# A change to a kernel

A Trainium2 kernel in raw Bass. Each change is traced through the code before it is run; then its result is given, and at the end why.

## The inputs

From the reference program:

~~~python
kernel_name = 'mk_audio_tower_d1_tok_audfeat256_r4_fa98e5'
~~~

The reference program's inputs, by name, type and shape:

~~~text
x: float32 [32, 1, 10240]
L0_tok_conv0_w: float32 [128, 1, 10]
L0_tok_conv0_b: float32 [128]
L0_tok_conv1_w: float32 [128, 128, 8]
L0_tok_conv1_b: float32 [128]
L0_tok_conv2_w: float32 [128, 128, 4]
L0_tok_conv2_b: float32 [128]
L0_tok_conv3_w: float32 [128, 128, 4]
L0_tok_conv3_b: float32 [128]
L0_tok_n0_w: float32 [128]
L0_tok_n0_b: float32 [128]
L0_tok_n1_w: float32 [128]
L0_tok_n1_b: float32 [128]
L0_tok_n2_w: float32 [128]
L0_tok_n2_b: float32 [128]
L0_tok_n3_w: float32 [128]
L0_tok_n3_b: float32 [128]
L0_tok_n4_w: float32 [128]
L0_tok_n4_b: float32 [128]
L0_tok_mlp_w1: float32 [128, 512]
L0_tok_mlp_b1: float32 [512]
L0_tok_mlp_w2: float32 [512, 512]
L0_tok_mlp_b2: float32 [512]
L0_tok_mlp_w3: float32 [512, 1]
L0_tok_mlp_b3: float32 [1]
L0_attn_x_mix: float32 [6, 64]
L0_attn_W_r: float32 [64, 64]
L0_attn_W_k: float32 [64, 64]
L0_attn_W_v: float32 [64, 64]
L0_attn_W_o: float32 [64, 64]
L0_attn_A_w: float32 [64, 64]
L0_attn_B_w: float32 [64, 64]
L0_attn_b_w: float32 [64]
L0_attn_A_a: float32 [64, 64]
L0_attn_B_a: float32 [64, 64]
L0_attn_b_a: float32 [64]
L0_attn_A_g: float32 [64, 128]
L0_attn_B_g: float32 [128, 64]
L0_attn_k_k: float32 [64]
L0_attn_k_a: float32 [64]
L0_attn_r_k: float32 [64]
L0_attn_gn_w: float32 [64]
L0_attn_gn_b: float32 [64]
L0_ffn_Wq_pk: float32 [64, 512]
L0_ffn_pk_keys: float32 [2, 64, 8, 32]
L0_ffn_Wq: float32 [64, 512]
L0_ffn_keys_table: float32 [32768, 64]
L0_ffn_values_table: float32 [32768, 64]
L0_ffn_Wo: float32 [512, 64]
~~~

## The kernel

This version passes the check below. Parts that the changes do not touch are left out, as marked.

~~~python
import math
import concourse.bass as bass
from concourse import mybir
from contextlib import ExitStack
F32 = mybir.dt.float32
U32 = mybir.dt.uint32
BF16 = mybir.dt.bfloat16
ALU = mybir.AluOpType
ACT = mybir.ActivationFunctionType
AX = mybir.AxisListType
BATCH = 32
WAVE = 10240
C = 128
P = 128
# ... lines 15 to 17 left out
PH = T0 // T1
WIN = S0 * (PH - 1) + K0
MLP = 512
MC = MLP // P
HEADS = 8
NKEY = 64
TOPK = 16
HALF = HEADS // 2
# ... lines 26 to 35 stand in the diff
NCAND = sum((b - a) * n for a, b, n in RECTS)
EARLY_RECTS = [(0, 1, 8), (1, 2, 4), (2, 4, 2), (4, 8, 1)]
NEARLY = sum((b - a) * n for a, b, n in EARLY_RECTS)
RECT_AT = [sum((b - a) * n for a, b, n in RECTS[:k]) for k in range(len(RECTS))]
CODE = 8192.0
LEVELS = 6
# ... lines 42 to 48 stand in the diff
LN_SCALE = 2.0 ** 30
LOWEST = -3.0e38
FUTURE = 1.0e30
CONST = {}
# ... lines 53 to 58 left out
NCONST = _at
CONST_FIRST = CONST["upto"][0]
STACK = {"r": (0, 64, 0), "k": (64, 64, 2), "w": (128, 64, 1), "a": (192, 64, 4), "v": (256, 64, 3), "g": (320, 128, 5)}
NSTACK = 448
def constants():
# ... lines 64 to 66 left out
    def put(name, a):
        at, n = CONST[name]
# ... lines 69 to 87 left out
    put("merge_t", np.concatenate(merges, 1))
    put("future", FUTURE * (t > s))
    return out
# ... lines 91 to 97 stand in the diff
    with ctx:
        def sb(name, shape, dt=F32):
            return ctx.enter_context(nc.sbuf_tensor(name, shape, dt))
        def sem(name):
            return ctx.enter_context(nc.semaphore(name))
        cst = sb("cst", [P, NCONST])
        def const(name, a=0, b=None, rows=P):
            at, n = CONST[name]
            return cst[0:rows, at + a:at + (n if b is None else b)]
# ... lines 107 to 194 left out
        fin = sb("fin", [P, HEADS, TOPK])
        finp = sb("finp", [P, HEADS, TOPK], U32)
        early = sb("early", [P, HEADS, NEARLY])
        place = sb("place", [P, HEADS, TOPK])
        pick = sb("pick", [P, NKEY * TOPK])
# ... lines 200 to 224 stand in the diff
        neg = sb("neg", [P, P])
# ... lines 226 to 231 left out
        bank = [ctx.enter_context(nc.psum_tensor(f"bank{i}", [P, 512], F32)) for i in range(8)]
        conv_bank, var_bank = bank[0], bank[1]
        mx, my = bank[2], bank[3]
        head_bank, pair_bank, acc_bank = bank[4], (bank[5], bank[6]), bank[7]
        score_ps, kvt_ps, q_ps = head_bank[:, 0:P], head_bank[:, P:2 * P], head_bank[0:D, 2 * P:3 * P]
# ... lines 237 to 240 left out
        s_loaded_3 = sem("s_loaded_3")
# ... lines 242 to 273 left out
        s_route = sem("s_route")
        s_second = sem("s_second")
# ... lines 276 to 282 stand in the diff
        s_d_w = sem("s_d_w")
        s_d_sum = sem("s_d_sum")
        s_kvd = sem("s_kvd")
# ... lines 286 to 292 stand in the diff
        s_q = sem("s_q")
        s_kv = sem("s_kv")
        s_score = sem("s_score")
# ... lines 296 to 306 left out
        def wait_apart(eng, sem, value):
            eng.wait_ge(sem, value)
            if not isinstance(value, int):
                eng.sem_inc(s_waited, 1)
# ... lines 311 to 328 left out
        R = {k: n for n, k in enumerate((
# ... lines 330 to 336 left out
        NROUTE, NSECOND = len(R), len(R2)
# ... lines 338 to 341 left out
            return [(f"k{n}", (6.8, 2, 1, 0.5)[n - 1]), (f"s{n}", 0.7), (f"w{n}", 1.0), (f"x{n}", 1.2), (f"y{n}", 0.8), (f"h{n}", 0.8)]
# ... lines 343 to 356 stand in the diff
                  + [("z1p", 1.6), ("z1", 2.4), ("z2p", 3.5), ("z2b", 0.8), ("z2", 0.9), ("z3", 0.8), ("imp_t", 1.0), ("imp", 0.5), ("cums", 1.0),
# ... lines 358 to 368 left out
        M_HOPS = MIX_HOPS + choose_hops(2) + [("w_next", 0.8)]
# ... lines 370 to 407 stand in the diff
                     for stage, names, ats, (start, end) in segments for k, (at, name) in enumerate(zip(ats, names))]
            return [(stage, name) for _, stage, _, name in sorted(order)]
        names = lambda hops: [n for n, _ in hops]
# ... lines 411 to 417 stand in the diff
            def step(tb, mb, prev, cur, t=(0.0, 1.0), m=(0.0, 1.0), r=(0.0, 1.0)):
                segments = []
                for stage, n, span in ((0, tb, t), (1, mb, m), (2, cur, r)):
                    if n is not None:
                        segments.append((stage, HOPS[stage], AT[stage], span))
                for stage in (3, 4, 5):
                    before, now = HOPS[stage]
                    if prev is not None:
                        segments.append((stage, before, AT[stage][:len(before)], (0.0, 1.0)))
                    if cur is not None:
                        segments.append((stage, now, AT[stage][len(before):], (0.0, 1.0)))
                of = lambda program, *n: program(*n) if n[-1] is not None else iter(())
                shares = [of(tokenizer, tb), of(mixer, mb), of(second, cur), dense(prev, cur), sums(prev, cur), scores(prev, cur)]
                nxt = [next(g, None) for g in shares]
                for stage, name in merged(segments):
                    if nxt[stage] == name:
                        nxt[stage] = next(shares[stage], None)
                assert nxt == [None] * 6, nxt
            step(0, None, None, None)
            step(1, 0, None, None, t=(0.5, 1.15), m=(0.0, 1.0))
            step(2, 1, None, 0)
            for b in range(1, BATCH - 2):
                step(b + 2, b + 1, b - 1, b)
            step(None, BATCH - 1, BATCH - 3, BATCH - 2)
            step(None, None, BATCH - 2, BATCH - 1)
            step(None, None, BATCH - 1, None)
        def in_turn(count, late, unit, first, last):
            def both(prev, cur):
                if prev is not None:
                    for u in range(count - late, count):
                        yield from unit(prev, u)
                    yield from last(prev)
                if cur is not None:
                    yield from first(cur)
                    for u in range(count - late):
                        yield from unit(cur, u)
# ... lines 454 to 461 stand in the diff
                 (mlp2[:, :, :], mw2.rearrange("(k p) n -> p k n", p=P)),
                 (mlp3[:, :], mw3.broadcast_to([P, MLP])), (mlpb[:, 0:MC], mb1), (mlpb2[:, :], mb2.broadcast_to([P, MLP])),
                 (mlpb[:, MC:], mb3.broadcast_to([P, 1])),
                 (proj[0:D, :], stack), (proj[D:P, :], stack),
                 (lora_w[:, :], bw), (lora_a[:, :], ba), (lora_g[:, :], bg), (v64[:, :], vec64),
# ... lines 467 to 474 stand in the diff
        def _(sp):
# ... lines 476 to 492 left out
            for dst, src in LOADS_3:
                sp.dma_start(dst, src).then_inc(s_loaded_3, 16)
# ... lines 495 to 506 left out
        def _(pool):
# ... lines 508 to 510 left out
            def gathers(b):
# ... lines 512 to 521 stand in the diff
                                                ).then_inc(s_got[g], 16)
# ... lines 523 to 525 left out
        def _(pe):
            mm, tr = nc.tensor.matmul, nc.tensor.transpose
            pe.wait_ge(s_loaded_0, FIRST)
            mm(mx[:, 0:4], const("center"), chan[:, 0:4], start=True, stop=True).then_inc(s_bias_ps, 1)
            pe.wait_ge(s_conv0_ready, 1)
            def routing_weights():
                pe.wait_ge(s_loaded_2, REST)
                for n in range(2 * HEADS):
                    h, p = n // 2, n % 2
                    at = (p * HEADS + h) * D
# ... lines 536 to 538 left out
            def variance(b, n):
                pe.wait_ge(s_sq, b * 4 + n + 1)
                mm(var_bank[:, 0:LEN[n]], const("ones"), square[:, 0:LEN[n]], start=True, stop=True).then_inc(s_var, 1)
            def tokenizer(b):
                for r in range(PH):
# ... lines 544 to 553 left out
                    mm(var_bank[:, :], const("ones"), square[:, :], start=True, stop=True).then_inc(s_var0, 1)
# ... lines 555 to 581 left out
                mm(var_bank[:, P:2 * P], h3[:, :], const("center"), start=True, stop=True).then_inc(s_feat_ps, 1)
# ... lines 583 to 587 left out
                mm(var_bank[:, 3:4], const("ones"), imp[:, 1:2], start=True, stop=True).then_inc(s_cums, 1)
# ... lines 589 to 593 left out
            def mixer(b):
# ... lines 595 to 599 left out
                mm(mx[D:P, 0:P], ln[:, :], const("shift_diff"), start=True, stop=True).then_inc(s_mpe, 1)
                yield "proj"
                act("xd")
                for n, k in enumerate("rkwa"):
                    at, w, _ = STACK[k]
                    mm(my[0:D, n * P:(n + 1) * P], proj[:, at:at + w], xd[:, :], start=True, stop=True)
                at, w, _ = STACK["g"]
                mm(mx[:, P:2 * P], proj[:, at:at + w], xd[:, :], start=True, stop=True)
                at, w, _ = STACK["v"]
                mm(mx[:, 2 * P:2 * P + D], xd[:, :], proj[:, at:at + w], start=True, stop=True).then_inc(s_mpe, 1)
# ... lines 610 to 616 left out
                mm(my[0:D, 384:512], const("ones", 0, D, rows=D), kks[:, :], start=True, stop=True).then_inc(s_mpe, 1)
# ... lines 618 to 649 left out
                tr(my[0:D, 256:384], og[:, 1, :], const("ident")).then_inc(s_mpe, 1)
# ... lines 651 to 655 left out
                tr(mx[0:D, 0:P], ln[:, :], const("ident")).then_inc(s_mpe, 1)
                yield "sims"
                act("x2")
                if isinstance(b, int) and b == 0:
                    pe.wait_ge(s_route_w, 1)
                rw = route_w[:, :, :, :].rearrange("p h s k -> p (h s k)")
                mm(my[:, :], x2[:, b % 2, :], rw[:, 0:512], start=True, stop=True)
# ... lines 663 to 676 stand in the diff
                    last.then_inc(s_d_ps, 1)
# ... lines 678 to 725 stand in the diff
                if h < NG:
# ... lines 727 to 733 stand in the diff
                yield f"l{p}"
                pe.wait_ge(s_exp, n + 1)
                tr(prob_ps, ex[:, :], const("ident")).then_inc(s_prob_ps, 1)
# ... lines 737 to 739 left out
            pipeline(pe, tokenizer, mixer, nothing, dense, nothing, in_turn(HEADS, SCORES_LATE, head, nothing, nothing))
        @block.scalar
        def _(act):
            a = nc.scalar.activation
            exp_and_ln = lambda: nc.scalar.preload_act_table_set("natural_log_exp_and_others")
# ... lines 745 to 750 stand in the diff
                    a(square[:, :], conv_bank[:, :], ACT.Square, bias=cbias[:, 0:1]).then_inc(s_sq0, 1)
                    yield f"e{r}"
                    act.wait_ge(s_var0, b * 4 + r + 1)
                    a(rstd[:, :], var_bank[:, :], ACT.Ln, scale=1.0 / (C - 1), bias=eps[:, 0:1]).then_inc(s_log0, 1)
                    act.wait_ge(s_log0, b * 4 + r + 1)
                    a(rstd[:, :], rstd[:, :], ACT.Exp, scale=-0.5).then_inc(s_rstd0, 1)
# ... lines 757 to 759 left out
                    a(h0[:, r, u:u + T1], normed[:, :], ACT.Relu, scale=chan[:, 4:5], bias=chan[:, 9:10]).then_inc(s_h0, 1)
# ... lines 761 to 777 left out
                a(feat[:, :], var_bank[:, P:2 * P], ACT.Copy).then_inc(s_feat, 1)
                yield "imp_t"
                act.wait_ge(s_z3, b + 1)
                a(imp[:, 0:1], z3[:, :], ACT.Tanh, scale=0.5, bias=half_b3[:, :]).then_inc(s_imp_t, 1)
                exp_and_ln()
                yield from norm(b, 3, tok[:, :])
            def norm(b, n, dst):
# ... lines 785 to 790 left out
                a(rstd[:, 0:w], var_bank[:, 0:w], ACT.Ln, scale=1.0 / (C - 1), bias=eps[:, 0:1]).then_inc(s_log, 1)
                act.wait_ge(s_log, b * 4 + n + 1)
                a(rstd[:, 0:w], rstd[:, 0:w], ACT.Exp, scale=-0.5).then_inc(s_rstd, 1)
# ... lines 794 to 797 left out
                a(dst, normed[:, 0:w], ACT.Relu, scale=chan[:, 5 + n:6 + n], bias=chan[:, 10 + n:11 + n]).then_inc(s_h, 1)
            def mixer(b):
# ... lines 800 to 807 left out
                a(mrstd[:, :], mlog[:, :], ACT.Exp, scale=-0.5).then_inc(s_mact, 1)
                yield "xd_t"
                mpe("xd")
                a(xd[:, :], mx[:, 0:P], ACT.Copy).then_inc(s_mact, 1)
# ... lines 812 to 814 left out
                a(lin_a[:, :], my[0:D, 3 * P:4 * P], ACT.Copy).then_inc(s_mact, 1)
                a(sig_g[:, :], mx[:, P:2 * P], ACT.Tanh, scale=0.5).then_inc(s_mact, 1)
# ... lines 817 to 819 left out
                a(sig_wa[:, 0, :], mx[0:D, 0:P], ACT.Tanh, scale=0.5, bias=v64h[:, 0:1]).then_inc(s_mact, 1)
                a(sig_wa[:, 1, :], mx[0:D, 320:448], ACT.Tanh, scale=0.5, bias=v64h[:, 1:2]).then_inc(s_mact, 1)
                a(gate[:, :], mx[:, 448:512], ACT.Copy).then_inc(s_mact, 1)
# ... lines 823 to 825 left out
                a(dec_up[:, :], cdec[:, :], ACT.Exp, scale=DECAY, bias=mid[:, 0:1]).then_inc(s_mact, 1)
                a(dec_dn[:, :], cdec[:, 1:P + 1], ACT.Exp, scale=-DECAY, bias=mid[:, 1:2]).then_inc(s_mact, 1)
                yield "nrm"
                dve("nmax")
                a(kklog[:, :], kkn[:, :], ACT.Ln, scale=LN_SCALE).then_inc(s_mact, 1)
                own("nlog")
                a(kkn[:, :], kklog[:, :], ACT.Exp, scale=-0.5, bias=eps[0:D, 2:3]).then_inc(s_mact, 1)
# ... lines 833 to 836 left out
                a(mrstd[:, :], mlog[:, :], ACT.Exp, scale=-0.5).then_inc(s_mact, 1)
                yield "og_tc"
                mpe("og_t")
                a(og_t[:, :], my[0:D, 256:384], ACT.Copy).then_inc(s_mact, 1)
# ... lines 841 to 844 left out
                a(mrstd[:, :], mlog[:, :], ACT.Exp, scale=-0.5).then_inc(s_mact, 1)
                yield "x2c"
                mpe("x2")
                if b > 1:
                    act.wait_ge(s_q_ps, (b - 1) * HEADS)
                a(x2[:, b % 2, :], mx[0:D, 0:P], ACT.Copy).then_inc(s_mact, 1)
# ... lines 851 to 853 left out
                if later:
                    act.wait_ge(s_route, (b - 1) * NROUTE + R["idx"])
                a(sm[:, 0:512], my[:, :], ACT.Copy).then_inc(s_simcp, 1)
                if later:
                    act.wait_ge(s_d_ps, b)
                a(sm[:, 512:1024], mx[:, :], ACT.Copy).then_inc(s_simcp, 1)
                yield "e"
                act.wait_ge(s_route, b * NROUTE + R["shift"])
                a(fexp[:, 0:HALF, :], fexp[:, 0:HALF, :], ACT.Exp).then_inc(s_fexp, 1)
            def second(b):
                yield "e"
                act.wait_ge(s_second, b * NSECOND + R2["shift"])
                a(fexp[:, HALF:HEADS, :], fexp[:, HALF:HEADS, :], ACT.Exp).then_inc(s_fexp2, 1)
                yield "lnf"
                act.wait_ge(s_second, b * NSECOND + R2["fsum"])
# ... lines 869 to 917 stand in the diff
                if h < NG:
                    a(kvt[:, :], kvt_ps, ACT.Copy).then_inc(s_kv, 1)
                yield f"j{p}"
                act.wait_ge(s_neg, n + 1)
                if not isinstance(b, int) or n > 0:
                    act.wait_ge(s_y, n)
                a(vw[:, :], vw_ps, ACT.Copy).then_inc(s_vw, 1)
                a(ex[:, :], neg[:, :], ACT.Exp, scale=-1.0, bias=nmax[:, :], accum_out=esum[:, :]).then_inc(s_exp, 1)
                yield f"m{p}"
                act.wait_ge(s_prob_ps, n + 1)
                a(prob_t[:, :], prob_ps, ACT.Copy).then_inc(s_prob_t, 1)
# ... lines 929 to 931 left out
        def _(vec):
            v = nc.vector
            tt, ts, stt, cp = v.tensor_tensor, v.tensor_scalar, v.scalar_tensor_tensor, v.tensor_copy
# ... lines 935 to 966 left out
            def copy_routing_weights():
# ... lines 968 to 970 left out
                cp(rw[:, 512:1024], pair_bank[1][0:D, :]).then_inc(s_route_w, 1)
# ... lines 972 to 981 left out
            def tokenizer(b):
# ... lines 983 to 996 left out
                cp(h0[:, 3, T1:T1 + 1], h0[:, 3, T1 - 1:T1]).then_inc(s_pad, 1)
                if isinstance(b, int) and b == 0:
                    rest_of_setup()
                for n, (h, w) in enumerate(((h1, T1), (h2, T2))):
# ... lines 1001 to 1004 left out
                    cp(h[:, w + 1:w + 2], h[:, w - 1:w]).then_inc(s_pad, 1)
# ... lines 1006 to 1008 left out
                tt(z2[:, :], conv_bank[:, :], mlpb2[:, :], ALU.add).then_inc(s_z2b, 1)
# ... lines 1010 to 1022 left out
                ts(ramp[:, 0, 0:D], const("neg_iota"), cums[:, 0:1], 0.0, ALU.add, ALU.max).then_inc(s_ramp, 1)
                ts(ramp[:, 1, 0:D], const("neg_iota"), cums[:, 1:2], 0.0, ALU.add, ALU.max).then_inc(s_ramp, 1)
                vec.wait_ge(s_ramp, b * 6 + 4)
                tt(dramp[:, :], ramp[:, 0, :], ramp[:, 1, :], ALU.subtract).then_inc(s_ramp, 1)
                vec.wait_ge(s_ramp, b * 6 + 5)
                tt(wmat[:, :], dramp[:, 0:D], dramp[:, 1:D + 1], ALU.subtract).then_inc(s_ramp, 1)
# ... lines 1029 to 1031 left out
            def mixer(b):
                def step(key, ins):
                    ins.then_inc(s_mdve, 1)
                    wait = wait_apart if "stats" in key or key in HOP_ENDS else type(vec).wait_ge
                    wait(vec, s_mdve, b * NV + V[key])
# ... lines 1037 to 1125 left out
                step("ln2", ts(ln[:, :], res[:, b % 2, :], mv[:, 0:1], mrstd[:, :], ALU.subtract, ALU.mult))
# ... lines 1127 to 1133 stand in the diff
                yield "r0"
                wait_apart(vec, s_simcp, simcp)
                lists = [(h, k) for h in range(HALF * part, HALF * part + HALF) for k in range(2)]
                rest = lambda h: (sims_d, DENSE.index(h)) if h in DENSE else (sims, h)
# ... lines 1138 to 1144 left out
                for h, k in lists:
                    dst, at = rest(h)
# ... lines 1147 to 1149 left out
                for h, k in lists:
                    dst, at = rest(h)
# ... lines 1152 to 1154 left out
                for h, k in lists:
                    dst, at = rest(h)
                    last = v.max_index(topi[:, h, k, 8:16], top[:, 0, h, k, 8:16], dst[:, at, k, :])
                step("idx", last)
            def choose(first, end, gathered, step):
# ... lines 1160 to 1199 left out
                at = 0
# ... lines 1201 to 1226 left out
            def route(b):
                def step(key, ins):
                    ins.then_inc(s_route, 1)
                    wait_apart(vec, s_route, b * NROUTE + R[key])
                yield from top16(0, step, b * 2 + 1)
                yield from choose(0, HALF, HALF, step)
                yield "rows"
                rows_to_gpsimd(b, 0, HALF)
                yield "w_next"
# ... lines 1236 to 1242 stand in the diff
                    wait_apart(vec, s_second, b * NSECOND + R2[key])
                ds = slice(NG, HEADS)
                yield from top16(1, step, b * 2 + 2)
                yield from choose(HALF, HEADS, NG, step)
# ... lines 1247 to 1263 left out
                for i in range(ND):
                    for k in range(2):
                        full = [P, NKEY // 2, TOPK]
                        yield f"o{i}{2 * k}"
                        for half in range(2):
                            a, z = half * NKEY // 2, (half + 1) * NKEY // 2
                            last = tt(apart[:, a:z, :], misses[:, i, k, :].unsqueeze(1).broadcast_to(full),
                                      const("key_code", a, z).unsqueeze(2).broadcast_to(full), ALU.add)
# ... lines 1272 to 1274 left out
                yield "w2"
# ... lines 1276 to 1284 stand in the diff
                for i, h in enumerate(DENSE):
                    last = ts(sims[:, h, 0, :], sims[:, h, 0, :], fin[:, h, 0:1], lnf[:, i:i + 1], ALU.subtract, ALU.subtract)
# ... lines 1287 to 1301 stand in the diff
                return iter(())
            def head(b, p):
# ... lines 1304 to 1307 left out
                wait_apart(vec, s_score, n + 1)
# ... lines 1309 to 1319 left out
                vec.wait_ge(s_y, n + 1)
# ... lines 1321 to 1335 stand in the diff
    import numpy as np
    import concourse.bacc as bacc
    from concourse.bass_utils import run_bass_kernel_spmd
# ... lines 1339 to 1341 left out
    at = S0 * PH * np.arange(T1)[None, :] + np.arange(WIN)[:, None]
# ... lines 1343 to 1367 left out
~~~

## The check

Each version is built for the chip and then run in the instruction-level simulator with its race detector on. The run must end, and the outputs must be finite and agree with the reference within bounds. A version can fail by a data race, a semaphore race, a deadlock, NaN or inf, wrong values, a read of memory that it has not written, or a refusal by the build. The simulator fills memory that was never written with NaN and refuses most reads of bytes that still belong to an earlier tile. The race detector takes semaphore waits and drains, with what follows from them, as order. Queue order serves between TensorE's matmuls and transposes, except in the row-tile case below; on another engine it does not order a compute instruction's write after an earlier compute instruction's read, whatever the distance. It also counts as data races, when nothing orders them, two engines on one PSUM bank and 32-partition quadrant, reads included; two matmuls from different row tiles of one tiling mode into one bank and quadrant; and two Pool instructions in which different Q7 cores both read or both write the same 16 partitions, the cores being counted from each operand's start partition. A wait on an engine's compute instruction covers its earlier compute instructions. Most reads of SBUF or PSUM bytes last written under another tensor's name are refused, padding included.

## Change 1, to the kernel above

~~~diff
--- before.py
+++ after.py
@@ -26,10 +26,8 @@
 DENSE = (6, 7)
 ND = len(DENSE)
 NG = HEADS - ND
-ORDER = (0, 1, 2, 3, 6, 4, 5, 7)
 CHUNKS = NKEY * NKEY // P
-GROUPS = CHUNKS // 2
-DIAG = (0, 1, 2, 3, 4, 5)
+UNITS = CHUNKS
 LORA = 64
 DECAY = -0.6065306597126334
 RECTS = [(0, 1, 16), (1, 2, 8), (2, 4, 5), (4, 8, 3), (8, 16, 1)]
@@ -42,7 +40,8 @@
 SUMS_LATE = 2
 SCORES_LATE = 5
 DENSE_LATE = 14
-NGB = 3
+NGB = 4
+NDG = 2
 EPS = 1e-5
 GN_EPS = D * 1e-5
 NORM_MIN = 1e-12
@@ -91,7 +90,8 @@
 def key_pairs():
     import numpy as np
     k, row = np.arange(P)[:, None], np.arange(NKEY * NKEY)[None, :]
-    return ((k == row % NKEY) | (k - NKEY == row // NKEY)).astype(np.float32)
+    pairs = ((k == row % NKEY) | (k - NKEY == row // NKEY)).astype(np.float32)
+    return np.ascontiguousarray(pairs.reshape(P, P, CHUNKS).transpose(0, 2, 1)).reshape(P, -1)
 def tower(nc, x, consts, pairs, w0, w1, w2, w3, cvec, mw1, mw2, mw3, mb1, mb2, mb3, stack, mix, bw, ba, bg, vec64,
           wo_attn, gn, wqpk, keys, wq, table, wo_ffn, out):
     ctx = ExitStack()
@@ -200,25 +200,25 @@
         rowf = sb("rowf", [P, HEADS, TOPK])
         fexp = sb("fexp", [P, HEADS, TOPK])
         fsum = sb("fsum", [P, HEADS])
-        w_next = sb("w_next", [P, HALF, TOPK])
         sims_d = sb("sims_d", [P, ND, 2, NKEY])
         chosen = sb("chosen", [P, ND, NCAND])
         misses = sb("misses", [P, ND, 2, TOPK])
         depth = sb("depth", [P, ND, TOPK])
         dist = sb("dist", [P, ND, 2, NKEY])
         lnf = sb("lnf", [P, ND])
-        d_in = sb("d_in", [P, ND, P])
-        d_rank = sb("d_rank", [P, ND, P], BF16)
-        sel_rank = sb("sel_rank", [P, CHUNKS, P], BF16)
+        d_top = sb("d_top", [P, 2, ND, P], BF16)
+        d_mid = sb("d_mid", [P, ND, P], BF16)
+        d_low = sb("d_low", [P, ND, P], BF16)
+        d_rem = sb("d_rem", [P, ND * P])
+        sel = sb("sel", [P, CHUNKS, P], BF16)
         tab = sb("tab", [P, ND, CHUNKS, P])
-        sel = sb("sel", [P, CHUNKS, P])
         d_exp = sb("d_exp", [P, 2, 2, P])
         d_w = sb("d_w", [P, 2, 2, P])
         kvd = sb("kvd", [P, ND, P])
         rows = sb("rows", [P, HEADS * TOPK], U32)
-        weight = sb("weight", [P, HEADS, TOPK])
+        weight = sb("weight", [P, 2, NG, TOPK])
         got = sb("got", [P, NGB, TOPK, P])
-        diag = sb("diag", [P, TOPK, P])
+        diag = sb("diag", [P, NDG, TOPK, P])
         qt = sb("qt", [D, P])
         kvt = sb("kvt", [P, P])
         vw = sb("vw", [P, D])
@@ -276,7 +276,11 @@
         s_lnf = sem("s_lnf")
         s_fexp2 = sem("s_fexp2")
         s_weight2 = sem("s_weight2")
+        s_sel = sem("s_sel")
         s_d_ps = sem("s_d_ps")
+        s_d_top = sem("s_d_top")
+        s_d_rem = sem("s_d_rem")
+        s_d_mid = sem("s_d_mid")
         s_d_in = sem("s_d_in")
         s_pairs = sem("s_pairs")
         s_d_exp = sem("s_d_exp")
@@ -286,7 +290,6 @@
         s_simcp = sem("s_simcp")
         s_fexp = sem("s_fexp")
         s_rows = sem("s_rows")
-        s_weight = sem("s_weight")
         s_got = [sem(f"s_got{i}") for i in range(NGB)]
         s_scaled = sem("s_scaled")
         s_q_ps = sem("s_q_ps")
@@ -343,14 +346,14 @@
         def level(lv):
             return [(f"p{lv}", 0.7), (f"pc{lv}", 0.5), (f"t{lv}", 1.0), (f"tc{lv}", 0.6)]
         def head_hops(p):
-            return [(f"d{p}", 5.0 if ORDER[p] in DIAG else 1.2), (f"f{p}", 0.8), (f"g{p}", 1.5), (f"i{p}", 0.8),
+            return [(f"d{p}", 5.0 if p < NG else 1.2), (f"f{p}", 0.8), (f"g{p}", 1.5), (f"i{p}", 0.8),
                     (f"j{p}", 1.2), (f"l{p}", 1.0), (f"k{p}", 0.3), (f"m{p}", 0.6), (f"y{p}", 1.0), (f"z{p}", 0.5)]
         def sum_hops(h):
             return [(f"a{h}{k}", 1.5) for k in range(0, TOPK, SCALES)]
         def group_hops(u):
-            last = u == ND * GROUPS - 1
+            last = u == UNITS - 1
             return ([(f"p{u + 1}", 1.2)] if not last else []) + (
-                [(f"v{u - 1}", 0.9)] if u else []) + ([(f"k{u - 1}", 0.4)] if u and u % GROUPS == 0 else []) + (
+                [(f"v{u - 1}", 0.9)] if u else []) + (
                 [(f"x{u}", 0.6), (f"w{u}", 0.8)]) + ([(f"v{u}", 0.9), (f"k{u}", 0.4)] if last else [])
         T_HOPS = (quarter(0) + quarter(1) + quarter(2) + quarter(3)
                   + [("pad0", 0.6)] + layer(1) + [("pad1", 0.5)] + layer(2) + [("pad2", 0.5)] + layer(3)
@@ -370,38 +373,16 @@
         SECOND_HOPS = (choose_hops(1) + [("repd", 0.5), ("depth", 1.2), ("codes", 0.5)]
                        + [(f"o{i}{k}", t) for i in range(ND) for k, t in ((0, 1.2), (1, 1.2), (2, 1.2), (3, 1.2))]
                        + [("w2", 0.8), ("lnf", 0.5), ("sh", 0.4)])
-        DENSE_HOPS = [("dt", 1.4), ("dc", 0.8), ("p0", 1.2)] + [x for u in range(ND * GROUPS) for x in group_hops(u)]
-        DENSE_CUT = len(DENSE_HOPS) - sum(len(group_hops(u)) for u in range(ND * GROUPS - DENSE_LATE, ND * GROUPS))
+        DENSE_HOPS = ([("dt", 1.4), ("dc", 0.8), ("dr", 0.5), ("dm", 0.5), ("dl", 0.5), ("p0", 1.2)]
+                      + [x for u in range(UNITS) for x in group_hops(u)])
+        DENSE_CUT = len(DENSE_HOPS) - sum(len(group_hops(u)) for u in range(UNITS - DENSE_LATE, UNITS))
         AT = (
-            (
-                0, 12, 24, 36, 48, 60, 72, 94, 123, 159, 169, 181, 183, 205, 207, 229, 263, 306, 316, 333, 337, 354,
-                359, 378, 386, 388, 436, 465, 475, 499, 511, 516, 528, 547, 576, 578, 600, 602, 619, 627, 643, 646,
-                663, 675, 713, 718, 752, 781, 839, 884, 887, 892, 925, 928, 947, 957, 961, 969, 981, 986, 993),
-            (
-                2, 14, 27, 39, 51, 63, 92, 130, 145, 176, 186, 202, 227, 241, 246, 258, 260, 296, 318, 323, 349,
-                357, 366, 369, 383, 393, 405, 431, 448, 453, 472, 487, 494, 501, 504, 506, 513, 523, 525, 530, 533,
-                542, 545, 564, 566, 581, 583, 588, 590, 593, 598, 614, 622, 624, 631, 639, 641, 653, 660, 687, 699,
-                704, 740, 747, 754, 761, 769, 771, 773, 807, 814, 819, 831, 834, 841, 877, 882, 904, 906, 908, 923,
-                935, 976),
-            (
-                5, 17, 29, 41, 53, 65, 96, 99, 147, 149, 152, 171, 193, 212, 217, 236, 248, 267, 270, 313, 345, 347,
-                361, 364, 390, 400, 412, 417, 419, 451, 467, 470, 492),
-            (
-                7, 19, 31, 43, 55, 67, 70, 77, 82, 84, 87, 89, 106, 111, 113, 120, 125, 133, 137, 154, 157, 161,
-                164, 166, 178, 188, 190, 222, 224, 231, 234, 251, 272, 275, 277, 282, 284, 287, 292, 294, 299, 325,
-                328, 340, 371, 407, 410, 424, 427, 429, 439, 443, 455, 458, 460, 480, 489, 496, 520, 540, 552, 557,
-                569, 573, 605, 607, 617, 629, 634, 636, 648, 651, 665, 667, 670, 672, 682, 684, 689, 692, 694, 696,
-                701, 716, 723, 728, 730, 733, 735, 737, 749, 759, 764, 766, 790, 793, 795, 798, 800, 802, 805, 817,
-                822, 827, 836, 843, 853, 855, 858, 860, 863, 870, 872, 875, 880, 889, 896, 899, 911, 918, 920, 930,
-                933, 949, 952, 954, 959, 964, 971, 983, 988, 995),
-            (
-                108, 128, 135, 219, 255, 280, 304, 335, 373, 398, 422, 434, 535, 720, 725, 742, 745, 783, 786, 812,
-                829, 894, 916, 937, 940),
-            (
-                10, 22, 34, 46, 58, 75, 80, 101, 104, 116, 118, 140, 142, 173, 195, 198, 200, 210, 214, 239, 243,
-                253, 265, 289, 301, 308, 311, 320, 330, 342, 352, 376, 381, 395, 402, 414, 441, 446, 463, 477, 482,
-                484, 508, 518, 537, 549, 554, 559, 561, 571, 586, 595, 610, 612, 655, 658, 677, 680, 706, 708, 711,
-                757, 776, 778, 788, 810, 824, 846, 848, 851, 865, 867, 901, 913, 942, 945, 966, 973, 978, 990, 998),
+            (0, 12, 24, 36, 48, 60, 72, 94, 123, 159, 169, 181, 183, 205, 207, 229, 263, 306, 316, 333, 337, 354, 359, 378, 386, 388, 436, 465, 475, 499, 511, 516, 528, 547, 576, 578, 600, 602, 619, 627, 643, 646, 663, 675, 713, 718, 752, 781, 839, 884, 887, 892, 925, 928, 947, 957, 961, 969, 981, 986, 993),
+            (2, 14, 27, 39, 51, 63, 92, 130, 145, 176, 186, 202, 227, 241, 246, 258, 260, 296, 318, 323, 349, 357, 366, 369, 383, 393, 405, 431, 448, 453, 472, 487, 494, 501, 504, 506, 513, 523, 525, 530, 533, 542, 545, 564, 566, 581, 583, 588, 590, 593, 598, 614, 622, 624, 631, 639, 641, 653, 660, 687, 699, 704, 740, 747, 754, 761, 769, 771, 773, 807, 814, 819, 831, 834, 841, 877, 882, 904, 906, 908, 923, 935, 976),
+            (5, 17, 29, 41, 53, 65, 96, 99, 147, 149, 152, 171, 193, 212, 217, 236, 248, 267, 270, 313, 345, 347, 361, 364, 390, 400, 412, 417, 419, 451, 467, 470, 492),
+            (7, 19, 31, 43, 55, 67, 70, 77, 82, 84, 87, 89, 106, 111, 113, 120, 125, 133, 137, 154, 157, 161, 164, 166, 178, 188, 190, 222, 224, 231, 234, 251, 272, 275, 277, 282, 284, 287, 292, 294, 299, 325, 328, 340, 371, 407, 410, 424, 427, 429, 439, 443, 455, 458, 460, 480, 489, 496, 520, 520.001, 520.002, 520.003, 540, 552, 557, 569, 573, 605, 607, 617, 629, 634, 636, 648, 651, 665, 667, 670, 672, 682, 684, 689, 692, 694, 696, 701, 716, 723, 728, 730, 733, 735, 737, 749, 759, 764, 766, 790, 793, 795, 798, 800, 802, 805, 817, 822, 827, 836, 843, 853, 855, 858, 860, 863, 870, 872, 875, 880, 889, 896, 899, 911, 918, 920, 930, 933, 949, 952, 959, 964, 971, 983, 988, 995),
+            (108, 128, 135, 219, 255, 280, 304, 335, 398, 422, 434, 535, 720, 725, 742, 745, 783, 786, 812, 829, 894, 916, 937, 940),
+            (10, 22, 34, 46, 58, 75, 80, 101, 104, 116, 118, 140, 142, 173, 195, 198, 200, 210, 214, 239, 243, 253, 265, 289, 301, 308, 311, 320, 330, 342, 352, 376, 381, 395, 402, 414, 441, 446, 463, 477, 482, 484, 508, 518, 537, 549, 554, 559, 561, 571, 586, 595, 610, 612, 655, 658, 677, 680, 706, 708, 711, 757, 776, 778, 788, 810, 824, 846, 848, 851, 865, 867, 901, 913, 942, 945, 966, 973, 978, 990, 998),
         )
         def merged(segments):
             order = [(start + (end - start) * at / 1000, stage, k, name)
@@ -411,7 +392,7 @@
         HOPS = (names(T_HOPS), names(M_HOPS), names(SECOND_HOPS),
                 (names(DENSE_HOPS[DENSE_CUT:]), names(DENSE_HOPS[:DENSE_CUT])),
                 (names([x for h in range(NG - SUMS_LATE, NG) for x in sum_hops(h)]),
-                 ["hand_w"] + names([x for h in range(NG - SUMS_LATE) for x in sum_hops(h)])),
+                 names([x for h in range(NG - SUMS_LATE) for x in sum_hops(h)])),
                 (names([x for p in range(HEADS - SCORES_LATE, HEADS) for x in head_hops(p)]),
                  ["hand_x"] + names([x for p in range(HEADS - SCORES_LATE) for x in head_hops(p)])))
         def pipeline(eng, tokenizer, mixer, second, dense, sums, scores):
@@ -454,8 +435,8 @@
             return both
         def nothing(*_):
             return iter(())
-        qpk = got[0:32, 0, 0:8, :].rearrange("p k d -> p (k d)")
-        pkk = got[0:32, 0, 8:16, :].rearrange("p k d -> p (k d)")
+        qpk = diag[0:32, 0, 0:8, :].rearrange("p k d -> p (k d)")
+        pkk = diag[0:32, 0, 8:16, :].rearrange("p k d -> p (k d)")
         LOADS_0 = [(cst[:, 0:CONST_FIRST], consts[:, 0:CONST_FIRST]), (chan[:, :], cvec)]
         LOADS_1 = [(conv_w[1][:, :, :], w1), (conv_w[2][:, :, :], w2), (conv_w[3][:, :, :], w3)]
         LOADS_2 = [(mlp1[:, :], mw1), (cst[:, CONST_FIRST:], consts[:, CONST_FIRST:]),
@@ -467,8 +448,9 @@
                  (attn_wo[:, :], wo_attn), (gnb[:, :, :], gn.rearrange("(o a) d -> o a d", o=1).broadcast_to([P, 2, D])),
                  (qpk, wqpk), (pkk, keys), (ffn_wq[:, :], wq),
                  (ffn_wo[D:P, :, :], wo_ffn.rearrange("(h d) n -> d h n", d=D))]
-        LOADS_3 = [(sel[:, :, :], pairs.rearrange("k (c y) -> k c y", y=P))]
-        LOADS_3 += [(tab[:, i, :, :], table[h * NKEY * NKEY:(h + 1) * NKEY * NKEY, :].rearrange("(c p) d -> p c d", p=P))
+        spread = got[:, 0:2, :, :].rearrange("p g k d -> p (g k d)")
+        LOADS_3 = [(spread, pairs)]
+        LOADS_3 += [(tab[:, i, :, :], table[h * NKEY * NKEY:(h + 1) * NKEY * NKEY, :].rearrange("(p c) d -> p c d", c=CHUNKS))
                     for i, h in enumerate(DENSE)]
         FIRST, CONVS, REST = 16 * (len(LOADS_0) + PH), 16 * len(LOADS_1), 16 * (len(LOADS_2) + 1)
         @block.sync
@@ -512,10 +494,13 @@
                 for h in range(NG):
                     if h % HALF == 0:
                         wait_apart(pool, s_rows, b * 2 + h // HALF + 1)
-                    g = h % NGB
-                    if h >= NGB or b > 0:
-                        past, at = (b, h - NGB) if h >= NGB else (b - 1, h - NGB + NG)
-                        wait_apart(pool, s_q_ps, past * HEADS + ORDER.index(at) + 1)
+                    if b == 0 and h == 0:
+                        pool.wait_ge(s_sel, 1)
+                    n = b * NG + h
+                    g = n % NGB
+                    if n >= NGB:
+                        past, at = (n - NGB) // NG, (n - NGB) % NG
+                        pool.wait_ge(s_q_ps, past * HEADS + at + 1)
                     for k in range(TOPK):
                         pool.indirect_dma_start(got[:, g, k, :], None, table,
                                                 bass.IndirectOffsetOnAxis(ap=rows[:, h * TOPK + k:h * TOPK + k + 1], axis=0)
@@ -663,14 +648,14 @@
                 mm(mx[:, :], x2[:, b % 2, :], rw[:, 512:1024], start=True, stop=True).then_inc(s_mpe, 1)
             def dense(prev, cur):
                 if prev is not None:
-                    yield from groups(prev, range(ND * GROUPS - DENSE_LATE, ND * GROUPS))
+                    yield from groups(prev, range(UNITS - DENSE_LATE, UNITS))
                 if cur is not None:
                     yield "dt"
                     if isinstance(cur, int) and cur == 0:
                         pe.wait_ge(s_loaded_3, 16 * len(LOADS_3))
                     wait_apart(pe, s_second, cur * NSECOND + R2["shifted"])
                     if not isinstance(cur, int) or cur > 0:
-                        pe.wait_ge(s_d_w, cur * ND * GROUPS)
+                        pe.wait_ge(s_d_w, cur * UNITS)
                     for i, h in enumerate(DENSE):
                         tr(pair_bank[0][:, i * P:(i + 1) * P], sims[:, h, :, :].rearrange("p s k -> p (s k)"), const("ident"))
                         last = tr(pair_bank[0][:, (ND + i) * P:(ND + i + 1) * P], dist[:, i, :, :].rearrange("p s k -> p (s k)"), const("ident"))
@@ -678,48 +663,48 @@
                     yield "p0"
                     wait_apart(pe, s_d_in, cur + 1)
                     pair_scores(cur, 0)
-                    yield from groups(cur, range(ND * GROUPS - DENSE_LATE))
+                    yield from groups(cur, range(UNITS - DENSE_LATE))
             def pair_scores(b, u):
                 if u > 1:
-                    pe.wait_ge(s_d_w, b * ND * GROUPS + u - 1)
-                i, c = u // GROUPS, 2 * (u % GROUPS)
-                for k in range(2):
-                    mm(pair_bank[u % 2][:, k * P:(k + 1) * P], sel[:, c + k, :], d_in[:, i, :], start=True, stop=True)
-                for k in range(2):
-                    last = mm(pair_bank[u % 2][:, (2 + k) * P:(3 + k) * P], sel_rank[:, c + k, :], d_rank[:, i, :], start=True, stop=True)
-                last.then_inc(s_pairs, 1)
+                    pe.wait_ge(s_d_w, b * UNITS + u - 1)
+                both, scores = pair_bank[u % 2][:, :], pair_bank[u % 2][:, 0:2 * P]
+                mm(both, sel[:, u, :], d_top[:, :, :, :].rearrange("k s i t -> k s (i t)"), start=True, stop=False)
+                mm(scores, sel[:, u, :], d_mid[:, :, :].rearrange("k i t -> k (i t)"), start=False, stop=False)
+                mm(scores, sel[:, u, :], d_low[:, :, :].rearrange("k i t -> k (i t)"), start=False, stop=True).then_inc(s_pairs, 1)
             def groups(b, which):
                 for u in which:
-                    if u + 1 < ND * GROUPS:
+                    if u + 1 < UNITS:
                         yield f"p{u + 1}"
                         pair_scores(b, u + 1)
                     if u:
                         yield from table_sum(b, u - 1)
-                    if u + 1 == ND * GROUPS:
+                    if u + 1 == UNITS:
                         yield from table_sum(b, u)
             def table_sum(b, u):
                 yield f"v{u}"
-                i, c = u // GROUPS, 2 * (u % GROUPS)
-                pe.wait_ge(s_d_w, b * ND * GROUPS + u + 1)
-                if c == 0 and (i or not isinstance(b, int) or b > 0):
-                    pe.wait_ge(s_kvd, b * ND + i)
-                for k in range(2):
-                    last = mm(acc_bank[:, i * P:(i + 1) * P], tab[:, i, c + k, :], d_w[:, u % 2, k, :],
-                              start=c + k == 0, stop=c + k == CHUNKS - 1)
+                pe.wait_ge(s_d_w, b * UNITS + u + 1)
+                if u == 0:
+                    if b > 0:
+                        pe.wait_ge(s_kvd, b)
+                    mm(acc_bank[:, 0:ND * P], const("neg_iota", 0, 1).broadcast_to([P, P]), cst[:, 0:ND * P], start=True, stop=False)
+                for i in range(ND):
+                    last = mm(acc_bank[:, i * P:(i + 1) * P], tab[:, i, u, :], d_w[:, u % 2, i, :],
+                              start=False, stop=u == UNITS - 1 and i == ND - 1)
                 last.then_inc(s_d_sum, 1)
             def head(b, p):
-                n, h = b * HEADS + p, ORDER[p]
+                n, h = b * HEADS + p, p
                 yield f"d{p}"
                 if p == 0:
                     pe.wait_ge(s_mact, b * NA + A["x2"])
                 if p or not isinstance(b, int) or b > 0:
                     wait_apart(pe, s_added, n)
                 last = mm(q_ps, ffn_wq[:, h * D:(h + 1) * D], x2[:, b % 2, :], start=True, stop=True)
-                if h in DIAG:
-                    wait_apart(pe, s_scaled, b * NG + h + 1)
-                    pe.wait_ge(s_got[h % NGB], (b * (NG // NGB) + h // NGB + 1) * 16 * TOPK)
+                if h < NG:
+                    j = b * NG + h
+                    pe.wait_ge(s_scaled, j + 1)
+                    pe.wait_ge(s_got[j % NGB], (j // NGB + 1) * 16 * TOPK)
                     for k in range(TOPK):
-                        last = mm(kvt_ps, got[:, h % NGB, k, :], diag[:, k, :], start=k == 0, stop=k == TOPK - 1)
+                        last = mm(kvt_ps, got[:, j % NGB, k, :], diag[:, j % NDG, k, :], start=k == 0, stop=k == TOPK - 1)
                 last.then_inc(s_q_ps, 1)
                 yield f"g{p}"
                 pe.wait_ge(s_q, n + 1)
@@ -727,7 +712,7 @@
                     pe.wait_ge(s_kv, b * NG + h + 1)
                     kt = kvt[:, :]
                 else:
-                    pe.wait_ge(s_kvd, b * ND + DENSE.index(h) + 1)
+                    pe.wait_ge(s_kvd, b + 1)
                     kt = kvd[:, DENSE.index(h), :]
                 mm(score_ps, qt[:, :], kt[0:D, :], start=True, stop=True)
                 mm(vw_ps, kt, ffn_wo[:, h, :], start=True, stop=True).then_inc(s_score, 1)
@@ -745,6 +730,9 @@
             exp_and_ln()
             act.wait_ge(s_conv0_ready, 1)
             def tokenizer(b):
+                if b == 1:
+                    act.wait_ge(s_loaded_3, 16 * len(LOADS_3))
+                    a(sel[:, :, :].rearrange("p c t -> p (c t)"), spread, ACT.Copy).then_inc(s_sel, 1)
                 for r in range(PH):
                     yield f"q{r}"
                     act.wait_ge(s_conv0, b * 4 + r + 1)
@@ -869,49 +857,42 @@
                 a(lnf[:, :], fsum[:, NG:HEADS], ACT.Ln).then_inc(s_lnf, 1)
             def dense(prev, cur):
                 if prev is not None:
-                    yield from groups(prev, range(ND * GROUPS - DENSE_LATE, ND * GROUPS))
+                    yield from groups(prev, range(UNITS - DENSE_LATE, UNITS))
                 if cur is not None:
                     yield "dc"
                     act.wait_ge(s_d_ps, cur + 1)
-                    if isinstance(cur, int) and cur == 0:
-                        act.wait_ge(s_loaded_3, 16 * len(LOADS_3))
-                        a(sel_rank[:, :, :].rearrange("p c t -> p (c t)"), sel[:, :, :].rearrange("p c t -> p (c t)"), ACT.Copy)
-                    a(d_in[:, :, :].rearrange("p i t -> p (i t)"), pair_bank[0][:, 0:ND * P], ACT.Copy)
-                    a(d_rank[:, :, :].rearrange("p i t -> p (i t)"), pair_bank[0][:, ND * P:2 * ND * P], ACT.Copy).then_inc(s_d_in, 1)
-                    yield from groups(cur, range(ND * GROUPS - DENSE_LATE))
+                    a(d_top[:, :, :, :].rearrange("p s i t -> p (s i t)"), pair_bank[0][:, 0:2 * ND * P], ACT.Copy).then_inc(s_d_top, 1)
+                    yield "dm"
+                    act.wait_ge(s_d_rem, cur + 1)
+                    a(d_mid[:, :, :].rearrange("p i t -> p (i t)"), d_rem[:, :], ACT.Copy).then_inc(s_d_mid, 1)
+                    yield from groups(cur, range(UNITS - DENSE_LATE))
             def groups(b, which):
                 for u in which:
-                    if u and u % GROUPS == 0:
-                        yield from keep(b, u - 1)
                     yield f"x{u}"
-                    act.wait_ge(s_pairs, b * ND * GROUPS + u + 1)
+                    act.wait_ge(s_pairs, b * UNITS + u + 1)
                     a(d_exp[:, u % 2, :, :].rearrange("p k t -> p (k t)"), pair_bank[u % 2][:, 0:2 * P], ACT.Exp).then_inc(s_d_exp, 1)
-                    if u + 1 == ND * GROUPS:
-                        yield from keep(b, u)
-            def keep(b, u):
-                i = u // GROUPS
-                yield f"k{u}"
-                act.wait_ge(s_d_sum, b * ND * GROUPS + u + 1)
-                if not isinstance(b, int) or b > 0:
-                    act.wait_ge(s_score, (b - 1) * HEADS + ORDER.index(DENSE[i]) + 1)
-                a(kvd[:, i, :], acc_bank[:, i * P:(i + 1) * P], ACT.Copy).then_inc(s_kvd, 1)
+                    if u + 1 == UNITS:
+                        yield f"k{u}"
+                        act.wait_ge(s_d_sum, b * UNITS + u + 1)
+                        if b > 0:
+                            act.wait_ge(s_score, b * HEADS)
+                        a(kvd[:, :, :].rearrange("p i t -> p (i t)"), acc_bank[:, 0:ND * P], ACT.Copy).then_inc(s_kvd, 1)
             def weighted(b, h):
                 for k0 in range(0, TOPK, SCALES):
                     yield f"a{h}{k0}"
                     if k0 == 0:
-                        if h:
-                            act.wait_ge(s_q_ps, b * HEADS + ORDER.index(h - 1) + 1)
-                        elif not isinstance(b, int) or b > 0:
-                            act.wait_ge(s_q_ps, (b - 1) * HEADS + ORDER.index(NG - 1) + 1)
+                        j = b * NG + h - NDG
+                        if j >= 0:
+                            act.wait_ge(s_q_ps, j // NG * HEADS + j % NG + 1)
                         if h == 0:
-                            act.wait_ge(s_weight, b + 1)
+                            act.wait_ge(s_route, b * NROUTE + R["w_next"])
                         if h == HALF:
                             act.wait_ge(s_weight2, b + 1)
                     for k in range(k0, k0 + SCALES):
-                        last = a(diag[:, k, :], const("ident"), ACT.Copy, scale=weight[:, h, k:k + 1])
+                        last = a(diag[:, (b * NG + h) % NDG, k, :], const("ident"), ACT.Copy, scale=weight[:, b % 2, h, k:k + 1])
                 last.then_inc(s_scaled, 1)
             def head(b, p):
-                n, h = b * HEADS + p, ORDER[p]
+                n, h = b * HEADS + p, p
                 yield f"f{p}"
                 act.wait_ge(s_q_ps, n + 1)
                 a(qt[:, :], q_ps, ACT.Copy, scale=-(D ** -0.5)).then_inc(s_q, 1)
@@ -1127,7 +1108,7 @@
             def rows_to_gpsimd(b, first, end):
                 if not isinstance(b, int) or b > 0:
                     for h in range(first, end):
-                        vec.wait_ge(s_got[h % NGB], ((b - 1) * (NG // NGB) + h // NGB + 1) * 16 * TOPK)
+                        vec.wait_ge(s_got[((b - 1) * NG + h) % NGB], (((b - 1) * NG + h) // NGB + 1) * 16 * TOPK)
                 a, z = first * TOPK, end * TOPK
                 tt(rows[:, a:z], rowf[:, :, :].rearrange("p h r -> p (h r)")[:, a:z], const("head_base", a, z), ALU.add).then_inc(s_rows, 1)
             def top16(part, step, simcp):
@@ -1236,7 +1217,9 @@
                 vec.wait_ge(s_fexp, b + 1)
                 step("fsum", v.tensor_reduce(fsum[:, 0:HALF], fexp[:, 0:HALF, :], AX.X, ALU.add))
                 step("frec", v.reciprocal(fsum[:, 0:HALF], fsum[:, 0:HALF]))
-                step("w_next", tt(w_next[:, :, :], fexp[:, 0:HALF, :], fsum[:, 0:HALF].unsqueeze(2).broadcast_to([P, HALF, TOPK]), ALU.mult))
+                if b > 1:
+                    vec.wait_ge(s_scaled, (b - 1) * NG)
+                step("w_next", tt(weight[:, b % 2, 0:HALF, :], fexp[:, 0:HALF, :], fsum[:, 0:HALF].unsqueeze(2).broadcast_to([P, HALF, TOPK]), ALU.mult))
             def second(b):
                 def step(key, ins):
                     ins.then_inc(s_second, 1)
@@ -1276,9 +1259,9 @@
                 vec.wait_ge(s_fexp2, b + 1)
                 step("fsum", v.tensor_reduce(fsum[:, HALF:HEADS], fexp[:, HALF:HEADS, :], AX.X, ALU.add))
                 step("frec", v.reciprocal(fsum[:, HALF:NG], fsum[:, HALF:NG]))
-                if not isinstance(b, int) or b > 0:
-                    vec.wait_ge(s_scaled, b * NG)
-                tt(weight[:, HALF:NG, :], fexp[:, HALF:NG, :], fsum[:, HALF:NG].unsqueeze(2).broadcast_to([P, NG - HALF, TOPK]),
+                if b > 1:
+                    vec.wait_ge(s_scaled, (b - 1) * NG)
+                tt(weight[:, b % 2, HALF:NG, :], fexp[:, HALF:NG, :], fsum[:, HALF:NG].unsqueeze(2).broadcast_to([P, NG - HALF, TOPK]),
                    ALU.mult).then_inc(s_weight2, 1)
                 yield "sh"
                 vec.wait_ge(s_lnf, b + 1)
@@ -1287,15 +1270,22 @@
                 step("shifted", last)
             def dense(prev, cur):
                 if prev is not None:
-                    yield from groups(prev, range(ND * GROUPS - DENSE_LATE, ND * GROUPS))
+                    yield from groups(prev, range(UNITS - DENSE_LATE, UNITS))
                 if cur is not None:
-                    yield from groups(cur, range(ND * GROUPS - DENSE_LATE))
+                    yield "dr"
+                    vec.wait_ge(s_d_top, cur + 1)
+                    tt(d_rem[:, :], pair_bank[0][:, 0:ND * P], d_top[:, 0, :, :].rearrange("p i t -> p (i t)"), ALU.subtract).then_inc(s_d_rem, 1)
+                    yield "dl"
+                    vec.wait_ge(s_d_mid, cur + 1)
+                    tt(d_low[:, :, :].rearrange("p i t -> p (i t)"), d_rem[:, :], d_mid[:, :, :].rearrange("p i t -> p (i t)"),
+                       ALU.subtract).then_inc(s_d_in, 1)
+                    yield from groups(cur, range(UNITS - DENSE_LATE))
             def groups(b, which):
                 for u in which:
                     yield f"w{u}"
-                    vec.wait_ge(s_d_exp, b * ND * GROUPS + u + 1)
-                    if u >= 2 or not isinstance(b, int) or b > 0:
-                        vec.wait_ge(s_d_sum, b * ND * GROUPS + u - 1)
+                    vec.wait_ge(s_d_exp, b * UNITS + u + 1)
+                    if u >= 2 or b > 0:
+                        vec.wait_ge(s_d_sum, b * UNITS + u - 1)
                     stt(d_w[:, u % 2, :, :].rearrange("p k t -> p (k t)"), pair_bank[u % 2][:, 2 * P:4 * P], TOPK - 0.5,
                         d_exp[:, u % 2, :, :].rearrange("p k t -> p (k t)"), ALU.is_lt, ALU.mult).then_inc(s_d_w, 1)
             def nothing_to_add(b, h):
@@ -1321,15 +1311,10 @@
                 if p == HEADS - 1 and (not isinstance(b, int) or b > 0):
                     wait_apart(vec, s_stored, b * 16)
                 stt(res_o[:, :] if p == HEADS - 1 else res[:, b % 2, :], y_ps, erec[:, :], res[:, b % 2, :], ALU.mult, ALU.add).then_inc(s_added, 1)
-            def hand_weights(b):
-                yield "hand_w"
-                if not isinstance(b, int) or b > 0:
-                    vec.wait_ge(s_scaled, b * NG - SUMS_LATE)
-                cp(weight[:, 0:HALF, :], w_next[:, :, :]).then_inc(s_weight, 1)
             def mixer_and_route(b):
                 yield from mixer(b)
                 yield from route(b)
-            pipeline(vec, tokenizer, mixer_and_route, second, dense, in_turn(NG, SUMS_LATE, nothing_to_add, hand_weights, nothing),
+            pipeline(vec, tokenizer, mixer_and_route, second, dense, in_turn(NG, SUMS_LATE, nothing_to_add, nothing, nothing),
                      in_turn(HEADS, SCORES_LATE, head, nothing, nothing))
 _OUT = (BATCH, C, D)
 def kernel(**inputs):
~~~

### Trace

1. The diff in order.
- Constants: `ORDER`, `GROUPS`, `DIAG` go; `UNITS = CHUNKS` = 32; `NGB` 3 to 4; `NDG = 2`.
- `key_pairs`: columns permuted from row-major into (chunk, partition) order.
- SBUF: `d_in`, `d_rank`, `sel_rank`, `w_next` go; `d_top`, `d_mid`, `d_low`, `d_rem` come; `sel` becomes BF16; `weight` and `diag` get two slots.
- Semaphores: `s_sel`, `s_d_top`, `s_d_rem`, `s_d_mid` added; `s_weight` removed.
- Hop lists and the `AT` tables: "dr", "dm", "dl" added; one `k` hop and "hand_w" removed.
- `qpk`/`pkk` move to `diag` slot 0; `pairs` is loaded into `got` slots 0 and 1; `tab` layout becomes `(p c)`.
- Pool gathers: ring of 4 indexed by `b * NG + h`.
- PE: bf16 three-part pair scores, `acc_bank` zeroing matmul, `head` with `h = p`.
- ACT: copy into `sel`, `d_top`/`d_mid` copies, one `kvd` copy per batch, `diag` ring, `head` with `h = p`.
- DVE: `w_next` step writes `weight`; `d_rem` and `d_low`; `hand_weights` removed.

2. Hop counts. Old dense list: dt, dc, 32 each of p, v, x, w, and 2 of k, giving 132. New: dt, dc, dr, dm, dl, 128, one k, giving 134. `AT[3]` gains 520.001 to 520.003 and loses 954, net +2. Sums: `AT[4]` has 24 entries for 6 heads of four hops (`SCALES` is unprinted; 24 entries and the removal of 373, the ninth, both fit 4). The counts agree.

3. Values of the split. `d_top[:, 0]` takes columns 0:256 (sims) and `d_top[:, 1]` columns 256:512 (dist) of `pair_bank[0]`, as the four transposes place them. Top, mid and low bf16 parts together carry the fp32 sims; dist already went through bf16 in `d_rank`. The matmul with start=True writes 512 columns in one bank; the two start=False ones add onto 0:256, where the bits are set. No error of value appears.

4. Could d_rem or d_low race? DVE waits `s_d_top`, writes `d_rem`, increments `s_d_rem`; ACT waits that, writes `d_mid`, increments `s_d_mid`; DVE waits that before reading `d_rem`, then fires `s_d_in`, which PE waits at "p0". The next batch passes through `s_d_ps` after PE's earlier matmuls. This chain is ordered.

5. `acc_bank`: the u == 0 matmul writes 256 columns with start=True using `const("neg_iota", 0, 1)`. The constant's value is in omitted lines; an iota starts at 0, so zero is plausible. Later matmuls add to both halves without clearing each other's bits.

6. `weight[:, b % 2]`: the write at b waits `s_scaled` >= (b-1)*6, all uses through batch b-2, so the slot is free. `spread` sits in `got[:, 0:2]`; Pool waits `s_sel` before its first gather. `qpk`, now in `diag`, is read during setup, with its lines partly left out.

7. Head order against the tuned positions. `HEADS - SCORES_LATE` = 3, so heads p = 3..7 of `prev` run first in a step, over the first 50 entries of `AT[5]`, ten per head. p3: d3 10, f3 22, up to z3 116. p4: d4 118, f4 140, g4 142. p5: d5 243, f5 253. p6: d6 352, f6 376, g6 381. p7: d7 482, f7 484, g7 508. Sums late heads are h = 4, 5: `AT[4]` gives a40 108, a44 128, a48 135, a412 219; a50 255, a54 280, a58 304, a512 335. All spans for stages 3 to 5 are (0.0, 1.0), so these numbers sort directly.

8. Does ACT ever wait for something behind its own later instruction? The body after `yield "f4"` runs at 140: `act.wait_ge(s_q_ps, n + 1)` with n = b*8+4. PE increments that in `head` p = 4. Before the change `ORDER[4]` was 6, a dense head with no diag, so only the q matmul was needed. Now h = 4 < NG: PE does `pe.wait_ge(s_scaled, j + 1)` with j = b*6+4, so 5 for b = 0.

9. Who raises `s_scaled` to 5? Only `weighted(b, 4)`, by `last.then_inc(s_scaled, 1)`, after the last of its hops, a412, at 219 on ACT. The ACT stream has f4 at 140 before a48's successor at 219. So ACT stands at f4 waiting for `s_q_ps` = 5; PE stands at d4 waiting for `s_scaled` = 5; the increment is behind f4 in ACT's in-order queue. The Trainium skill states the ScalarE queue is strict FIFO. Nothing else increments either semaphore.

10. Does the earlier schedule hide this? In the old order head 4 sat at p = 5, d5 243, after 219, and head 5 at p = 6, d6 352, after 335. The tables kept these numbers, while `ORDER` went away. Earlier heads are fine: d0 595 after a012 535, d1 757 after 745, d2 867 after 829, and head 3 at 10 follows a312 at 940 of the step before. So b = 0 reaches the cycle in `step(3, 2, 0, 1)`.

11. A second place. Head 6 is now p = 6; PE at g6, 381, does `pe.wait_ge(s_kvd, b + 1)`. The one `kvd` copy sits at k31, the 57th entry of `AT[3]`, 489, and waits for `s_d_sum` of all 32 units, with v31 at 480 on PE itself. PE would wait at 381 for a matmul it issues at 480. Formerly p = 4 used only the first half's `kvd`, kept by k15 in the preceding step, and head 7's g7 at 508 came after 489. This is a second cycle of the same kind.

12. Weighing. The data paths traced hold together; the issue orders do not. The f4/d4 cycle between ACT and PE depends on no timing and is met in the first step with `prev = 0`, before any output of the last heads. The PE self-wait at g6 stands behind it. The forecast is that the kernel stops for ever there.

Verdict before the run: it deadlocks (chance of passing: 3 in 100).

### Result

The version deadlocked.

~~~text
DeadlockException: Deadlock detected!
simulate(): machine quiescent with 17 timeline(s) still parked — deadlock:
  core 0 I-10322: parked on SemWait { wait: SyncWait { sync_type: semaphore, id: 166, ant_name: Some("s_scaled"), wait_mode: sem_ge_imm, wait_value: Some(5), wait_reg: None }, receive_overhead_ns: 12 }
  core 0 I-27763: parked on SemWait { wait: SyncWait { sync_type: semaphore, id: 167, ant_name: Some("s_q_ps"), wait_mode: sem_ge_imm, wait_value: Some(5), wait_reg: None }, receive_overhead_ns: 8 }
  core 0 I-40178: parked on SemWait { wait: SyncWait { sync_type: semaphore, id: 155, ant_name: Some("s_d_exp"), wait_mode: sem_ge_imm, wait_value: Some(24), wait_reg: None }, receive_overhead_ns: 11 }
  core 0 I-613: parked on SemWait { wait: SyncWait { sync_type: semaphore, id: 167, ant_name: Some("s_q_ps"), wait_mode: sem_ge_imm, wait_value: Some(5), wait_reg: None }, receive_overhead_ns: 8 }
[cut]
~~~

## Trying a fix

Steps 8 and 9 hold: PE's I-10322 wants `s_scaled` 5 and the `s_q_ps` 5 waits include f4's, ahead of a412. `s_d_exp` 24 is DVE behind ACT; the message is cut. Step 11 holds too. `SUMS_LATE = 1` and later head-6 positions supply both orders.

~~~diff
--- before.py
+++ after.py
@@ -38,5 +38,5 @@
 CODE = 8192.0
 LEVELS = 6
-SUMS_LATE = 2
+SUMS_LATE = 1
 SCORES_LATE = 5
 DENSE_LATE = 14
@@ -383,5 +383,5 @@
             (7, 19, 31, 43, 55, 67, 70, 77, 82, 84, 87, 89, 106, 111, 113, 120, 125, 133, 137, 154, 157, 161, 164, 166, 178, 188, 190, 222, 224, 231, 234, 251, 272, 275, 277, 282, 284, 287, 292, 294, 299, 325, 328, 340, 371, 407, 410, 424, 427, 429, 439, 443, 455, 458, 460, 480, 489, 496, 520, 520.001, 520.002, 520.003, 540, 552, 557, 569, 573, 605, 607, 617, 629, 634, 636, 648, 651, 665, 667, 670, 672, 682, 684, 689, 692, 694, 696, 701, 716, 723, 728, 730, 733, 735, 737, 749, 759, 764, 766, 790, 793, 795, 798, 800, 802, 805, 817, 822, 827, 836, 843, 853, 855, 858, 860, 863, 870, 872, 875, 880, 889, 896, 899, 911, 918, 920, 930, 933, 949, 952, 959, 964, 971, 983, 988, 995),
             (108, 128, 135, 219, 255, 280, 304, 335, 398, 422, 434, 535, 720, 725, 742, 745, 783, 786, 812, 829, 894, 916, 937, 940),
-            (10, 22, 34, 46, 58, 75, 80, 101, 104, 116, 118, 140, 142, 173, 195, 198, 200, 210, 214, 239, 243, 253, 265, 289, 301, 308, 311, 320, 330, 342, 352, 376, 381, 395, 402, 414, 441, 446, 463, 477, 482, 484, 508, 518, 537, 549, 554, 559, 561, 571, 586, 595, 610, 612, 655, 658, 677, 680, 706, 708, 711, 757, 776, 778, 788, 810, 824, 846, 848, 851, 865, 867, 901, 913, 942, 945, 966, 973, 978, 990, 998),
+            (10, 22, 34, 46, 58, 75, 80, 101, 104, 116, 118, 140, 142, 173, 195, 198, 200, 210, 214, 239, 243, 253, 265, 289, 301, 308, 311, 320, 330, 342, 352, 376, 490, 491, 493, 495, 497, 498, 500, 502, 503, 505, 508, 518, 537, 549, 554, 559, 561, 571, 586, 595, 610, 612, 655, 658, 677, 680, 706, 708, 711, 757, 776, 778, 788, 810, 824, 846, 848, 851, 865, 867, 901, 913, 942, 945, 966, 973, 978, 990, 998),
         )
         def merged(segments):
~~~

Head 4's sums now end at 940 of the preceding step, and head 5's at 219, before d5 at 243. The new a40 at 894 follows d2 at 867 and w2 at 467. g6 at 490 follows k31 at 489; g7 to z7 stay put. Both tables keep their counts. Left-out waits on mixer state, or a value or race fault that the deadlock hid, remain the risk; the printed orders favour a pass. Chance of passing: 77 in 100.

The patched version passed the check.

The pass confirms the two moves together on the simulator; no chip ran the patched version. They cure the fault: each increment that `d4`, `d5` and `g6` await from the sums now has an earlier position, and no wait was touched. Neither hunk ran alone. Given up: head 6's hops from `g6` on, with `d7` and `f7`, crowd into 490 to 505. By the printed orders, `SUMS_LATE = 1` could be replaced by moving positions in the last table: `d4` and `f4` past 219, with `d4` before `a00` at 398, and also `d5` and `f5` past 335, with `d5` before `a10` at 720, each with the hops behind it. Moving head 4 alone would leave head 5 stuck.

## Why change 1 failed

The deciding rule is in-order queues: the Trainium skill, on debugging hangs, lists unsatisfiable waits as a cause. A position in `AT` is safe when each awaited increment sorts before its wait. Before the change `ORDER` gave that: dense head 6 stood at `p = 4`, head 4 at `d5`, 243. The second cycle's rule is PE's own order: `g6` may not wait for sums that PE issues later. A chip would hang too (not run).

The trace in hindsight. The forecast was right. Steps 7 to 9 decided it, with the very values that the message shows.

The trace gave the numbers of a further cycle without naming it: with `SUMS_LATE = 2`, `d5` at 243 awaits the increment after `a512` at 335, which stands behind `f5` at 253 on ACT. The first deadlock came before it, and `SUMS_LATE = 1` removes it too.

Step 11's second cycle was not run: the first deadlock came before it. By the code it stands, since `g6` at 381 preceded PE's own `v31` at 480 and ACT's `k31` at 489. The patched version lacks it, with `g6` at 490, but no run had the first repair without the second.

Step 2 inferred `SCALES`, step 5 guessed the first value of `neg_iota`, and step 6 leaned on left-out setup lines. The pass agrees with these readings but does not print those lines.

To carry over. When a change reassigns which work a tuned schedule position carries, compare every new semaphore wait's position with the position of its increment, on the other engine's in-order stream or the engine's own, across the late and early halves of a step. An increment at a later position on another engine is only a delay, unless what leads to it waits, directly or through other engines, for something behind the wait; on the engine's own stream it is always a deadlock.
